# Two stacked non-local attention blocks with batch norm and residual addition

A Trainium2 kernel in Tile, and a series of changes to it. Each change is traced through the code, then its result is given.

`shifted_blocks` works through the eight entries of `ORDER` (four images, two layers), each with nine pairs of two 512-query runs and 18 key tiles. For each key tile TensorE puts scores in a `ps_sc` tile, ScalarE writes their shifted exponentials to an `exp` tile (for the last six key tiles of the last pair, to a part of an `x` tile), TensorE accumulates value products in `self.av`, and VectorE adds the exponentials up for the denominators. The last pair takes its own route: `last_denominators` builds the reciprocals, and `finish` adds the last key tiles by halves, scales, projects, adds the residual and stores. Tile derives the waits between engines from the tile accesses, and the `bufs` counts of the pools bound how far one engine runs ahead. `notes` gathers sums that `check` compares with limits, and `general_blocks` holds a second route that uses row maxima.

## The inputs

The reference program's inputs, by name, type and shape:

~~~text
x: float32 [4, 128, 96, 96]
L0_conv_g_w: float32 [64, 128]
L0_conv_g_b: float32 [64]
L0_conv_theta_w: float32 [64, 128]
L0_conv_theta_b: float32 [64]
L0_conv_phi_w: float32 [64, 128]
L0_conv_phi_b: float32 [64]
L0_conv_W_w: float32 [128, 64]
L0_conv_W_b: float32 [128]
L0_conv_bn_gamma: float32 [128]
L0_conv_bn_beta: float32 [128]
L0_conv_bn_mean: float32 [128]
L0_conv_bn_var: float32 [128]
L1_conv_g_w: float32 [64, 128]
L1_conv_g_b: float32 [64]
L1_conv_theta_w: float32 [64, 128]
L1_conv_theta_b: float32 [64]
L1_conv_phi_w: float32 [64, 128]
L1_conv_phi_b: float32 [64]
L1_conv_W_w: float32 [128, 64]
L1_conv_W_b: float32 [128]
L1_conv_bn_gamma: float32 [128]
L1_conv_bn_beta: float32 [128]
L1_conv_bn_mean: float32 [128]
L1_conv_bn_var: float32 [128]
~~~

## The kernel

This version passes the check below. Parts that the changes do not touch are left out, as marked.

~~~python
from contextlib import ExitStack
import concourse.bass as bass
import concourse.tile as tile
from concourse import mybir
from concourse.bass import ts
from concourse.masks import make_identity
from concourse._compat import with_exitstack
F32 = mybir.dt.float32
I32 = mybir.dt.int32
AF = mybir.ActivationFunctionType
ALU = mybir.AluOpType
AX = mybir.AxisListType
PSUM = bass.MemoryType.PSUM
P = 128
B, C, CI, H, W = 4, 128, 64, 96, 96
HW = H * W
NK = (H // 2) * (W // 2)
QT = 512
NQ = HW // QT
KT = 128
NKT = NK // KT
GT = 6
CC = 4 * W
MC = 384
NMC = NK // MC
BN_EPS = 1e-5
PARAMS = ["g_w", "g_b", "theta_w", "theta_b", "phi_w", "phi_b", "W_w", "W_b",
          "bn_gamma", "bn_beta", "bn_mean", "bn_var"]
PT = 2 * QT
NP = HW // PT
KB = 2
NB = NKT // KB
FIRST = 7
NU = 4
UB = 3
UN = 4 * W
UK = UN // 4
TB = NKT // 2
STEPS = (8, 9, 11, 12, 14, 17, 20, 23)
THETAS = 6
ALONE = (1, 10)
LOADS = (4, 12)
STORE = 3
DRAIN = 15
MIX = 22
FOLDS = (8, 9, 11, 12, 15), (17, 18, 20, 21, 24)
HALVES = (11, 1)
SOON = 8
NORM, PROJECT = (1, 11), (3, 13)
PREPARE = (1, 4, 10)
SQ = 32
EXPS = 5
WARM = (5, 3)
EXTRA = 6
CYCLE = 2 * NB
ORDER = ((0, 0), (1, 0), (0, 1), (2, 0), (1, 1), (3, 0), (2, 1), (3, 1))
SHIFT = 35.0
SUM_MIN, SUM_MAX = 1e-20, 1e30
NEWTON, NEWTON_LOW = 14, 2.0**-20
NEWTONS = (16, 18, 22, 25, 34, 36, 43, 52, 54, 58, 61, 70, 72, 79, 82, 88, 90, 94)
RESIDUAL, GROWTH = 4e-12, 16384.0
@with_exitstack
def shifted_blocks(ctx: ExitStack, tc: tile.TileContext, x: bass.AP, layers, out: bass.AP, flag):
    nc = tc.nc
    const = ctx.enter_context(tc.tile_pool(name="const", bufs=1))
    prep = ctx.enter_context(tc.tile_pool(name="prep", bufs=1))
    xp = ctx.enter_context(tc.tile_pool(name="xp", bufs=3))
    kvp = ctx.enter_context(tc.tile_pool(name="kvp", bufs=2))
    work = ctx.enter_context(tc.tile_pool(name="work", bufs=2))
    rowp = ctx.enter_context(
        tc.tile_pool(name="rowp", bufs=2, space=bass.MemoryType.DRAM)
    )
    ps_sc = ctx.enter_context(tc.tile_pool(name="ps_sc", bufs=2, space=PSUM))
    ps_av = ctx.enter_context(tc.tile_pool(name="ps_av", bufs=1, space=PSUM))
    ps_misc = ctx.enter_context(tc.tile_pool(name="ps_misc", bufs=2, space=PSUM))
# ... lines 76 to 78 left out
    ident = const.tile([P, P], F32, name="ident")
    make_identity(nc, ident)
    eps = const.tile([P, 1], F32, name="eps")
    nc.vector.memset(eps, BN_EPS)
    nshift = const.tile([P, 1], F32, name="nshift")
    nc.vector.memset(nshift, -SHIFT)
    ones = const.tile([P, CI], F32, name="ones")
    nc.vector.memset(ones, 1.0)
    extra = len(ORDER) * NP + 1
    notes = const.tile([P, extra + 2, 2], F32, name="notes")
    nc.vector.memset(notes, 0.0)
    square_rows = const.tile([SQ, P], F32, name="square_rows")
    stage = const.tile([P, NK], F32, name="stage")
    pooled = const.tile([P, UB * UK], F32, name="pooled")
    pooled_g = const.tile([P, 2, UB * UK], F32, name="pooled_g")
    sums = [const.tile([P, 2, UN], F32, name=f"sums_{i}") for i in range(2)]
    parts = const.tile([P, SQ], F32, name="parts")
    nc.vector.memset(parts, 1.0)
    limits = const.tile([P, 2], F32, name="limits")
    for i, limit in enumerate((SUM_MAX, 1.0 / SUM_MIN)):
        nc.vector.memset(limits[:, i : i + 1], limit)
    def new_x(b):
        return xp.tile([C, HW], F32, tag="x", name=f"x_{b}")
    third, used = new_x(2), [5 * HW // 6]
    def slice_of(n):
        used[0] += n
        return third[:, used[0] - n : used[0]]
    def load_part(b, xt, i, n):
        src = x[b].rearrange("c h w -> c (h w)")
        nc.sync.dma_start(out=xt[:, ts(i, HW // n)], in_=src[:, ts(i, HW // n)])
    def load_x(b, n=6):
        xt = new_x(b)
        for i in range(n):
            load_part(b, xt, i, n)
        return xt
    def as_row(src):
        return src.rearrange("(o c) -> o c", o=1)
    def transposed(src, rows, cols, name, ps=None):
        if ps is None:
            ps = ps_misc.tile([P, QT], F32, tag="misc", name=f"{name}_ps")
        nc.tensor.transpose(ps[:cols, :rows], src, ident[:rows, :rows])
        t = const.tile([cols, rows], F32, name=name)
# ... lines 121 to 124 left out
        def step(some):
            for i, j in some:
                nc.vector.transpose(dst[ts(j, SQ), ts(i, SQ)], src[ts(i, SQ), ts(j, SQ)])
        return [lambda n=n: step(squares[n : n + 4]) for n in range(0, len(squares), 4)]
    class Layer:
        def __init__(self, l, p):
            self.l, self.p, self.col = l, p, {}
        def load_gphi(self, engines):
            self.gphi_nat = prep.tile([2 * CI, C], F32, tag="gphi_nat", name=f"gphi_nat_{self.l}")
            for i, key in enumerate(("g", "phi")):
                engines[i].dma_start(out=self.gphi_nat[ts(i, CI), :], in_=self.p[f"{key}_w"])
        def load_theta(self, engine):
            self.theta_nat = prep.tile([CI, C], F32, tag="theta_nat", name=f"theta_nat_{self.l}")
            engine.dma_start(out=self.theta_nat, in_=self.p["theta_w"])
        def load_W(self, engine):
            self.W_nat = slice_of(CI)
            engine.dma_start(out=self.W_nat, in_=self.p["W_w"])
            self.g_b = slice_of(CI)
            engine.dma_start(out=self.g_b, in_=self.p["g_b"].partition_broadcast(C))
        def make_std(self):
            self.std = prep.tile([C, 1], F32, name=f"std_{self.l}")
            nc.scalar.activation(self.std, self.col["bn_var"], AF.Sqrt, bias=eps)
        def make_gphi(self):
            self.gphi = transposed(self.gphi_nat, 2 * CI, C, f"gphiT_{self.l}")
        def make_scale(self):
            self.W_bn = slice_of(CI)
            self.inv = prep.tile([C, 1], F32, name=f"inv_{self.l}")
# ... lines 152 to 154 left out
        def steps_gphi(self):
            self.gphi = const.tile([C, 2 * CI], F32, name=f"gphiT_{self.l}")
            return turned(self.gphi, self.gphi_nat)
        def steps_mixed(self):
            low, high = slice(0, CI), slice(CI, P)
            g, phi = slice(0, CI), slice(CI, 2 * CI)
            m = self.mixed = const.tile([P, 7, CI], F32, name=f"mixed_{self.l}")
            w, theta = self.gphi, self.theta
            sub, add = nc.vector.tensor_sub, nc.vector.tensor_add
            def crossed():
                nc.scalar.copy(m[low, 3, :], theta[high])
                nc.scalar.copy(m[high, 1:3, :], w[low].rearrange("p (i c) -> p i c", i=2))
                nc.scalar.copy(m[high, 5, :], theta[low])
# ... lines 168 to 180 left out
            def crossed_again():
                nc.scalar.copy(m[high, 6, :], m[low, 6, :])
                nc.scalar.copy(m[low, 0, :], m[high, 0, :])
            def last():
                add(m[high, 6, :], m[high, 6, :], w[high, phi])
            return [crossed, lower, upper, crossed_again, last]
        def steps_theta(self):
            self.theta = const.tile([C, CI], F32, name=f"thetaT_{self.l}")
            return turned(self.theta, self.theta_nat)
        def steps_W(self):
            W = self.W = const.tile([2 * CI, C], F32, name=f"WT_{self.l}")
            both = lambda: nc.scalar.copy(W[CI:, :], W[:CI, :])
            return [self.make_scale] + turned_later(W[:CI, :], self) + [both, self.make_shift]
        def make_shift(self):
            nc.vector.tensor_mul(self.g_b, self.g_b, self.W_bn)
            through = prep.tile([C, 1], F32, name=f"through_{self.l}")
            nc.vector.tensor_reduce(through, self.g_b, AX.X, ALU.add)
            shift = const.tile([C, 1], F32, name=f"shift_{self.l}")
# ... lines 199 to 204 left out
        def split_shift(self):
            self.upper, self.lower = (
                const.tile([C, 1], F32, name=f"shift_{self.l}_{i}") for i in range(2)
# ... lines 208 to 213 left out
        def step(n):
            if not made:
                made.extend(turned(dst, layer.W_bn))
            made[n]()
        return [lambda n=n: step(n) for n in range(2)]
    class Fold:
        def __init__(self):
# ... lines 221 to 227 left out
            for l, w in enumerate(ws):
                w.B = const.tile([P, CI], F32, name=f"BT_{l}")
        def own(self, l):
            return ts(l, CI), ts(1 - l, CI)
        def left(self, l):
            return ws[l].W[ts(l, CI), :CI]
        def right(self, l):
            return ws[l].W[ts(l, CI), CI:]
        def squares(self, l):
            A = ws[l].W_bn[:CI, :]
            nc.vector.tensor_tensor(self.square[:CI, :], A, A, op=ALU.mult)
            nc.vector.tensor_reduce(self.total[:CI, l : l + 1], self.square[:CI, :], AX.X, ALU.add)
            nc.scalar.copy(self.X[ts(1 - l, CI), l, :], A)
        def begin(self, name):
            self.pss = two_banks(f"fold_ps_{name}")
        def scale(self):
            ps = self.pss[0][:, :2]
            for h in range(2):
                nc.tensor.matmul(
                    ps[ts(h, CI), :], lhsT=ones[:CI, :], rhs=self.total[:CI, :],
                    start=True, stop=True,
                )
            nc.vector.reciprocal(self.alpha, ps)
# ... lines 251 to 267 left out
        def whole(self, c):
# ... lines 269 to 281 left out
            return step
        def product(self, rhs, to):
            pss = [self.pss[1 - l][:CI, ts(1, CI)] for l in range(2)]
            for l in range(2):
# ... lines 286 to 291 left out
        def first(self):
            self.product(self.right, self.B[:CI])
# ... lines 294 to 304 left out
        def mended(self):
            more = self.X[:CI]
            self.product(lambda l: self.rest[ts(l, CI), :], more)
            nc.vector.tensor_add(self.B[:CI], self.B[:CI], more)
        def keep(self):
            for l, w in enumerate(ws):
                for h in range(2):
                    nc.scalar.copy(w.B[ts(h, CI), :], self.B[:CI, l, :])
# ... lines 313 to 336 left out
        def together(self):
            nc.tensor.matmul(
                self.pss[1][:1, :1], lhsT=ones[:, :1], rhs=ones[:, :1], start=True, stop=True
            )
    def columns(wanted, name, engine, rows=None):
        if rows is None:
            rows = prep.tile([SQ, C], F32, name=f"rows_{name}")
# ... lines 344 to 350 left out
        def make():
            cols = const.tile([C, SQ], F32, name=f"cols_{name}")
# ... lines 353 to 357 left out
    def two_banks(name):
        return [ps_misc.tile([P, QT], F32, tag="misc", name=f"{name}_{i}") for i in range(2)]
    def crosswise(part, take):
        def half(step):
            for c in range(2):
                for i in range(2):
                    out, lhsT, rhs = part(i, ts(i ^ step, CI), c)
                    nc.tensor.matmul(out, lhsT=lhsT, rhs=rhs, start=step == 0, stop=step == 1)
        return (lambda: half(0)), (lambda: half(1)), take
    class Block:
        def __init__(self, xt, w, store, name):
            self.xt, self.w, self.store, self.name = xt, w, store, name
            self.whole, self.gphi = False, stage
        def begin_keys(self):
            name = self.name
            self.phi = kvp.tile([P, NK], F32, tag="phi", name=f"phi_{name}")
            self.gT = kvp.tile([P, NKT, CI], F32, tag="gT", name=f"gT_{name}")
            self.centre = kvp.tile([P, 1], F32, tag="centre", name=f"centre_{name}")
            if not self.whole:
                self.thetas = rowp.tile([P, HW // 2], F32, tag="thetas", name=f"thetas_{name}")
        def keys_of(self, k, c, h):
            if self.whole:
                return self.phi[ts(h, CI), ts(2 * k + c, CI)]
            plane = h if k < TB else 1 - h
            return self.planes()[ts(h, CI), plane, ts(2 * (k % TB) + c, CI)]
        def planes(self):
            return self.phi.rearrange("p (i n) -> p i n", i=2)
        def chunk(self, k, rows):
            first, height, left, width = ((0, 8, 0, 64), (8, 8, 0, 64), (0, 16, 64, 32))[k % 3]
            first += k // 3 * 16
            pixels = self.xt[rows, :].rearrange("p (h w) -> p h w", w=W)
            return pixels[:, first : first + height, left : left + width]
        def pool(self, k, ps):
# ... lines 391 to 396 left out
            )
        def products(self, k, ps, upper=True, lower=True):
            pixels = self.chunk(k, slice(0, P))
            n = pixels.shape[1] // 2
            some = slice(0 if upper else n, 2 * n if lower else n)
            cols = slice(0 if upper else QT // 2, QT if lower else QT // 2)
            for c in range(2):
                nc.tensor.matmul(
                    ps[ts(c, CI), cols], lhsT=self.w.gphi[:, ts(c, CI)],
                    rhs=pixels[:, some, :], start=True, stop=True,
                )
        def banks(self, j):
            name = f"gphi_ps_{self.name}_{j}"
            if j == FIRST - 1:
                ps = ps_av.tile([P, PT], F32, tag="av", name=name)
            elif j % 2 == 0:
                return two_banks(name)
            else:
                ps = ps_sc.tile([P, PT], F32, tag="sc", name=name)
# ... lines 416 to 431 left out
        def chunks(self, j):
            pss = two_banks(f"gphi_ps_{self.name}_{j}")
            def part(i, rows, c):
                return (
                    pss[i][ts(c, CI), :], self.w.gphi[rows, ts(c, CI)],
                    self.chunk(j * KB + i, rows),
                )
            def take():
                for i in range(2):
                    self.pool(j * KB + i, pss[i])
# ... lines 442 to 448 left out
        def centred(self, keys):
            nc.scalar.activation(
                self.phi[CI:, keys], self.gphi[CI:, keys], AF.Identity, bias=self.centre[CI:, :]
            )
        def copied(self, keys):
            nc.scalar.copy(self.phi[:CI, keys], self.phi[CI:, keys])
        def batch(self, j):
            self.centred(ts(j, KB * KT))
            self.copied(ts(j, KB * KT))
# ... lines 458 to 464 left out
    class Unit:
# ... lines 466 to 475 left out
        def columns(self, j):
            return ts(UB * self.u + j, UN)
        def pixels(self, j, rows):
            halves = self.blk.xt[rows, :].rearrange("p (c n) -> p c n", c=2)
            return halves[:, :, self.columns(j)]
        def build(self):
            low, high = slice(0, CI), slice(CI, P)
            one, two = sums
            def load(dst, src):
                return lambda: nc.sync.dma_start(out=dst(), in_=src())
            def add(dst, src):
                return lambda: nc.gpsimd.dma_start(out=dst(), in_=src(), accum_op=ALU.add)
            def x(j, rows):
                return lambda: self.pixels(j, rows)
            def of(tile, rows):
                return lambda: tile[rows]
# ... lines 492 to 507 left out
            ]
        def both(self, *some):
            self.pss = two_banks(f"unit_ps_{self.name}")
            self.A, self.B = (ps[:, :UN] for ps in self.pss)
# ... lines 512 to 516 left out
        def mixed(self, rows, i):
            return self.blk.w.mixed[rows, i, :]
        def part(self, lhsT, rhs, i):
            for c in range(2):
                nc.tensor.matmul(
                    self.pss[i][ts(c, CI), ts(i, UN // 2)], lhsT=lhsT, rhs=rhs[:, c, :],
                    start=True, stop=True,
                )
        def split(self):
            self.pss = two_banks(f"unit_ps_{self.name}")
            high = slice(CI, P)
            self.part(self.mixed(high, 0), self.pixels(0, high)[:, :, : UN // 2], 0)
        def split_rest(self):
            self.part(self.mixed(slice(0, CI), 0), self.half, 1)
        def split_sum(self):
            for i in range(2):
                cols = ts(i, UN // 2)
                nc.scalar.copy(self.s[:, 5, cols], self.pss[i][:, cols])
# ... lines 535 to 540 left out
        def second_sum(self):
            nc.vector.tensor_add(self.s[:, 3, :], self.s[:, 4, :], self.B)
# ... lines 543 to 548 left out
        def third_sum(self):
            nc.vector.tensor_add(self.s[:, 5, :], self.s[:, 5, :], self.A)
            nc.vector.tensor_sub(self.s[:, 2, :], self.s[:, 1, :], self.B)
            nc.vector.tensor_add(self.s[:, 3, :], self.s[:, 3, :], self.s[:, 2, :])
# ... lines 553 to 559 left out
        def fourth_sum(self):
            nc.vector.tensor_add(self.s[:, 1, :], self.s[:, 1, :], self.A)
            nc.vector.tensor_add(self.s[:, 5, :], self.s[:, 0, :], self.B)
# ... lines 563 to 589 left out
        def seventh(self):
            low, high = slice(0, CI), slice(CI, P)
            self.both((self.mixed(low, 5), sums[0][low]), (self.mixed(high, 5), sums[1][high]))
        def seventh_sum(self):
            bias = self.blk.w.col["theta_b"]
# ... lines 595 to 599 left out
        def eighth(self):
            low, high = slice(0, CI), slice(CI, P)
            self.both((self.mixed(low, 6), sums[0][low]), (self.mixed(high, 6), sums[0][high]))
        def eighth_sum(self):
            nc.vector.tensor_sub(self.s[:, 4, :], self.s[:, 4, :], self.A)
# ... lines 605 to 607 left out
        def put_theta(self, j, i):
            nc.sync.dma_start(out=self.blk.thetas[:, self.columns(j)], in_=self.s[:, i, :])
        def pool(self, side, j, i):
            to = pooled if side else pooled_g[:, self.u % 2, :]
            nc.vector.tensor_reduce(
                to[:, ts(j, UK)].rearrange("p (h w) -> p h w", w=W // 2),
                self.s[:, i, :].rearrange("p (h a w b) -> p h w a b", a=2, b=2, w=W // 2),
                AX.XY,
                ALU.max,
            )
        def pools(self):
# ... lines 619 to 622 left out
            ] + (
                [(23, lambda: self.square(0)), (24, lambda: self.square(1))] if self.u % 2 else []
            ) + ([(23, self.centring), (26, self.spread)] if self.u == 0 else [(24, self.spread)])
        def centring(self):
            centre = self.blk.centre
# ... lines 628 to 640 left out
        def mix(self):
            self.pss = two_banks(f"mix_ps_{self.name}")
            for c in range(2):
                for side in range(2):
                    nc.tensor.matmul(
                        self.pss[side][ts(c, CI), : UB * UK],
                        lhsT=self.blk.w.W[ts(side, CI), :CI],
                        rhs=pooled_g[ts(side, CI), c, :], start=True, stop=True,
                    )
        def take_mix(self):
# ... lines 651 to 661 left out
    class Pair:
        def __init__(self, blk, p, number):
            self.blk, self.p, self.number = blk, p, number
            self.name = f"{blk.name}_{p}"
            self.es = {}
            self.last = number == len(ORDER) * NP - 1
            self.folded = not blk.whole and number < late
        def weights(self, h, c):
            rows = ts(h, CI)
            if self.blk.whole:
                return self.blk.w.W[rows, ts(c, CI)]
            return self.blk.w.B[rows, :] if c else ident[rows, rows]
        def runs(self, full):
            if self.blk.whole:
                return full[:, ts(self.p, PT)].rearrange("p (r n) -> p r n", r=2)
            return full.rearrange("p (r n) -> p r n", r=2)[:, :, ts(self.p, QT)]
        def theta(self, ps):
            for h in range(2):
                nc.tensor.matmul(
                    ps[ts(h, CI), :], lhsT=self.blk.w.theta,
                    rhs=self.runs(self.blk.xt)[:, h, :], start=True, stop=True,
                )
        def load_theta(self):
            self.th = work.tile([P, QT], F32, tag="theta", name=f"theta_{self.name}", bufs=2)
            nc.sync.dma_start(out=self.th, in_=self.blk.thetas[:, ts(self.p, QT)])
        def theta_alone(self):
            pss = two_banks(f"theta_ps_{self.name}")
            def make():
                for c in range(2):
                    for r in range(2):
                        nc.tensor.matmul(
                            pss[r][ts(c, CI), :], lhsT=self.blk.w.theta[ts(r, CI), :],
                            rhs=self.runs(self.blk.xt)[ts(r, CI), c, :],
                            start=True, stop=True,
                        )
            def take():
                self.take_theta(pss[0])
                nc.vector.tensor_add(self.th, self.th, pss[1])
            return make, take
        def take_theta(self, ps):
            if self.number == 2:
                self.th = slice_of(QT)
            else:
                self.th = work.tile([P, QT], F32, tag="theta", name=f"theta_{self.name}", bufs=2)
            nc.scalar.activation(self.th, ps, AF.Identity, bias=self.blk.w.col["theta_b"])
        def scores(self, k, rowwise=False):
            ps = ps_sc.tile([P, PT], F32, tag="sc", name=f"sc_{self.name}_{k}")
            for i in range(4):
                h, c = divmod(i, 2) if rowwise else (i % 2, i // 2)
                nc.tensor.matmul(
                    ps[ts(c, CI), ts(h, QT)], lhsT=self.blk.keys_of(k, c, h),
                    rhs=self.th[ts(h, CI), :], start=True, stop=True,
                )
            if self.last and k >= NKT - EXTRA:
                if k == NKT - EXTRA:
                    self.extra = new_x("exps")
                e = self.extra[:, ts(k - NKT + EXTRA, PT)]
            else:
                e = work.tile([P, PT], F32, tag="exp", name=f"exp_{self.name}_{k}", bufs=EXPS)
            nc.scalar.activation(e, ps, AF.Exp, bias=nshift)
            self.es[k] = e
        def add_up(self, k):
            e = self.es[k]
            if k == 1:
                self.sum = work.tile([P, PT], F32, tag="sum", name=f"sum_{self.name}")
                nc.vector.tensor_add(self.sum, self.es[0], e)
            elif k > 1 and not (self.last and k == NKT - 1):
                nc.vector.tensor_add(self.sum, self.sum, e)
        def values(self, k):
            if k == 0:
                self.av = ps_av.tile([P, PT], F32, tag="av", name=f"av_{self.name}")
            e = self.es[k]
            for h in range(2):
                for r in range(2):
                    nc.tensor.matmul(
                        self.av[ts(h, CI), ts(r, QT)], lhsT=self.blk.gT[ts(r, CI), k, :],
                        rhs=e[ts(r, CI), ts(h, QT)],
                        start=(k == 0), stop=(k == NKT - 1),
                    )
            if k == NKT - 1 and not self.last:
                self.halves = work.tile([P, PT], F32, tag="halves", name=f"halves_{self.name}")
                nc.scalar.copy(self.halves, self.av)
        def half_values(self, k, i):
            n, e = QT // 2, self.es[k]
            for h in range(2):
                for r in range(2):
                    nc.tensor.matmul(
                        self.av[ts(h, CI), r * QT + i * n : r * QT + (i + 1) * n],
                        lhsT=self.blk.gT[ts(r, CI), k, :],
                        rhs=e[ts(r, CI), h * QT + i * n : h * QT + (i + 1) * n],
                        start=False, stop=(k == NKT - 1 and i == 1),
                    )
        def last_denominators(self):
            n = QT // 2
            self.rc = self.sum[:, :QT]
            own, other = self.rc[:, :n], self.rc[:, n:]
            den = ps_sc.tile([P, PT], F32, tag="sc", name="den_last_ps")[:, :n]
            for part in (self.sum, self.es[NKT - 1]):
                for i in range(2):
                    for h in range(2):
                        nc.tensor.matmul(
                            den[ts(2 * h + i, SQ), :], lhsT=ones[:, :SQ],
                            rhs=part[:, ts(h, QT)].rearrange(
                                "p (k q n) -> p q k n", q=2, n=P
                            )[:, i],
                            start=part is self.sum, stop=part is not self.sum,
                        )
            for k in range(n // P):
                nc.vector.reciprocal(own[:, ts(k, P)], den[:, ts(k, P)])
            nc.vector.tensor_reduce(notes[:, self.number, :1], den, AX.X, ALU.add)
            for k in range(n // P):
                cols = ts(k, P)
                nc.scalar.activation(
                    other[:, cols], own[:, cols], AF.Identity,
                    accum_out=notes[:, self.number + k, 1:],
                )
                for h in range(2):
                    even, odd = (slice(q * SQ, (q + 1) * SQ) for q in (2 * h, 2 * h + 1))
                    nc.scalar.copy(other[even, cols], own[odd, cols])
                    nc.gpsimd.tensor_copy(own[odd, cols], own[even, cols])
        def folds(self):
            low, high, n = slice(0, CI), slice(CI, P), QT // 2
            quads = [(i, i ^ 1, i % 2) for i in range(P // SQ)]
            folded = lambda: self.sum[:, :n]
            def cross():
                self.turned = work.tile(
                    [P, QT], F32, tag="turned", name=f"turned_{self.name}", bufs=1
                )
                nc.sync.dma_start(out=self.turned[low], in_=self.sum[high, :QT])
# ... lines 791 to 808 left out
            def turn():
# ... lines 810 to 814 left out
                both = work.tile([P, 2, SQ], F32, tag="both", name=f"both_{self.name}", bufs=1)
                nc.vector.transpose(both[:, 0, :], parts)
                nc.vector.reciprocal(both[:, 1, :], both[:, 0, :])
                nc.vector.tensor_reduce(notes[:, self.number, :], both, AX.X, ALU.add)
                self.rc = self.halves[:, QT:]
                row = rowp.tile([2, QT], F32, tag="row", name=f"row_{self.name}")
                for i in range(P // SQ):
                    nc.sync.dma_start(
                        out=row[i // 2 : i // 2 + 1, ts(i % 2, n)].rearrange(
                            "o (b k) -> o b k", k=SQ
                        ),
                        in_=both[i * SQ : i * SQ + m, 1, :],
                    )
                for h in range(2):
# ... lines 829 to 833 left out
        def turn(self, h):
            if h == 0:
                self.turned = work.tile(
                    [P, QT], F32, tag="turned", name=f"turned_{self.name}", bufs=1
                )
            nc.vector.transpose(self.turned, self.sum[:, ts(h, QT)])
# ... lines 840 to 843 left out
        def invert(self):
            four = square_rows.rearrange("p (k q) -> p k q", q=SQ)
            both = work.tile([P, 2, SQ], F32, tag="both", name=f"both_{self.name}", bufs=1)[:SQ]
            for k in range(P // SQ):
                nc.vector.transpose(four[:, k, :], parts[ts(k, SQ), :])
            nc.vector.tensor_reduce(
                both[:, 0, :], four.rearrange("p k q -> p q k"), AX.X, ALU.add
            )
            nc.vector.reciprocal(both[:, 1, :], both[:, 0, :])
            nc.vector.tensor_reduce(notes[:SQ, self.number, :], both, AX.X, ALU.add)
            self.rc = self.halves[:, QT:]
            rows = stage[CI : CI + 4, : QT // 2]
            nc.sync.dma_start(
                out=rows.rearrange("r (b k) -> r b k", k=SQ), in_=both[:, 1, :]
            )
            for i in range(4):
# ... lines 860 to 863 left out
        def add_halves(self):
            self.y = self.halves[:, :QT]
            if self.number < late:
                nc.gpsimd.dma_start(out=self.y, in_=self.halves[:, QT:], accum_op=ALU.add)
            else:
                nc.vector.tensor_add(self.y, self.y, self.halves[:, QT:])
        def normalise(self):
            nc.vector.tensor_mul(self.y, self.y, self.rc)
        def multiply(self):
            self.pss = two_banks(f"W_ps_{self.name}")
            n = QT // 2
            if self.folded:
                for c in range(2):
                    for h in range(2):
                        nc.tensor.matmul(
                            self.pss[h][ts(c, CI), :n], lhsT=self.blk.w.B[ts(h, CI), :],
                            rhs=self.y[ts(h, CI), ts(c, n)], start=True, stop=True,
                        )
                return
            for c in range(2):
                for h in range(2):
                    nc.tensor.matmul(
                        self.pss[h][ts(c, CI), :], lhsT=self.weights(h, c),
                        rhs=self.y[ts(h, CI), :], start=True, stop=True,
                    )
        def add_top(self):
# ... lines 890 to 895 left out
        def add(self):
            here = self.runs(self.blk.xt)
            w, n = self.blk.w, QT // 2
            if self.folded:
# ... lines 900 to 903 left out
                for c in range(2):
# ... lines 905 to 908 left out
                    )
            elif self.number < late:
                for h in range(2):
                    nc.scalar.activation(
# ... lines 913 to 918 left out
                )
            else:
                for h in range(2):
                    dst = here[:, h, :]
# ... lines 923 to 926 left out
        def put(self):
            if self.blk.store is not None:
                nc.sync.dma_start(out=self.runs(self.blk.store), in_=self.runs(self.blk.xt))
        def finish(self, check, result):
            n = QT // 2
            y = work.tile([P, PT], F32, tag="halves", name=f"halves_{self.name}")
            rc = self.rc.rearrange("p (q k n) -> p k q n", q=2, n=P)
            pss = [
                ps_sc.tile([P, PT], F32, tag="sc", name=f"W_ps_{self.name}_{i}").rearrange(
                    "p (h n) -> p h n", h=2
                )[:, :, :n] for i in range(2)
            ]
            def part(full, i):
                return self.runs(full)[:, :, ts(i, n)]
            for i in range(2):
                for k in range(NKT - 4, NKT):
                    self.half_values(k, i)
            for i in range(2):
                for r in range(2):
                    here = [
                        t[:, r * QT + i * n : r * QT + (i + 1) * n].rearrange(
                            "p (q n) -> p q n", n=P
                        ) for t in (y, self.av)
                    ]
                    nc.vector.tensor_mul(*here, rc[:, i])
                if i == 0:
                    check()
            for i in range(2):
                for r in range(2):
                    for c in range(2):
                        for h in range(2):
                            nc.tensor.matmul(
                                pss[i][ts(c, CI), h, :], lhsT=self.weights(h, c),
                                rhs=y[ts(h, CI), r * QT + i * n : r * QT + (i + 1) * n],
                                start=r == 0, stop=r == 1,
                            )
            for i in range(2):
                here = part(self.blk.xt, i)
                nc.vector.scalar_tensor_tensor(
                    here, pss[i], self.blk.w.shift, here, op0=ALU.add, op1=ALU.add
                )
                nc.sync.dma_start(out=part(self.blk.store, i), in_=here)
            result()
    def thetas(both):
        pss = two_banks(f"theta_ps_{both[0].name}")
        def part(i, rows, c):
            pair = both[i]
            return (
                pss[i][ts(c, CI), :], pair.blk.w.theta[rows, :],
                pair.runs(pair.blk.xt[rows, :])[:, c, :],
            )
        def take():
            for i in range(2):
                both[i].take_theta(pss[i])
        return crosswise(part, take)
    ws = [Layer(l, p) for l, p in enumerate(layers)]
    ws[0].load_gphi((nc.scalar, nc.sync))
# ... lines 984 to 989 left out
    nc.scalar.preload_act_table(AF.Sqrt)
    rest = ("bn_gamma", "bn_beta", "bn_mean", "W_b")
    other_cols = columns(
        [(w, key) for w in ws for key in rest] + [(ws[1], "theta_b")], "other", nc.sync
    )
    ws[0].load_W(nc.sync)
    blocks = []
    for b, l in ORDER:
        store = out[b].rearrange("c h w -> c (h w)") if l else None
        blocks.append(Block(None, ws[l], store, f"{b}_{l}"))
    def set_x(n):
        blocks[n].xt = xs[ORDER[n][0]]
    def begin(n):
        blocks[n].begin_keys()
    late = len(blocks) * NP - 2
    blocks[0].whole = True
    pairs = [Pair(blk, p, n * NP + p) for n, blk in enumerate(blocks) for p in range(NP)]
    total = len(pairs) * NB
    warm = ps_av.tile([P, PT], F32, tag="av", name="warm_ps")
    def busy(n):
        for i in range(n):
            nc.tensor.matmul(warm[:, :P], lhsT=ident, rhs=ident, start=True, stop=True)
    set_x(0)
    begin(0)
# ... lines 1014 to 1022 left out
    for j in range(1, FIRST):
        if j == 1:
            for i in range(KB):
                b0.pool(KB + i, second_batch[i])
            first_cols()
        else:
            b0.pooled(j)
        if j == 1:
            th = ps_sc.tile([P, PT], F32, tag="sc", name="theta_ps_0")[:, :QT]
            pairs[0].theta(th)
        if j == 3:
            pairs[0].take_theta(th)
# ... lines 1035 to 1044 left out
    def then(t, step):
        after[t] = after.get(t, []) + [step]
    fold = Fold()
    made = {}
    def part(w, what, i):
        if i == 0:
            made[w.l, what] = getattr(w, f"steps_{what}")()
        made[w.l, what][i]()
    def parts_of(w, what, times):
        for i, t in enumerate(times):
            then(t, lambda i=i: part(w, what, i))
    for i, step in enumerate(ws[0].steps_mixed()):
        then(3 + i, step)
# ... lines 1058 to 1066 left out
    parts_of(ws[1], "gphi", slow[:4])
    parts_of(ws[1], "theta", slow[4:6])
    parts_of(ws[1], "mixed", slow[6:])
    keys = {3 * j: (0, FIRST + j) for j in range(NB - FIRST)}
    squares = {0: [(1, 2)], 1: [(1, 3)], 5: [(2, k) for k in range(4)]}
    stages, tails, mixes, units = {}, {}, {}, {}
    def later(t, step):
        tails.setdefault(t, []).append(step)
    for n in range(1, len(blocks)):
# ... lines 1076 to 1078 left out
        for u in range(NU):
            unit, cycle = Unit(blocks[n], u), first + u * CYCLE
            units[n, u] = unit
            for i, t in enumerate(STEPS):
                assert cycle + t not in stages
                stages[cycle + t] = (unit, i)
            for i, step in unit.build() + unit.pools():
# ... lines 1086 to 1094 left out
    ends = {
        1: (1,), total - 3: (NKT - 8,), total - 2: (NKT - 7,), total - 1: (NKT - 6,), total: (),
    }
    def is_free(t):
        q, s = 2 * (t // CYCLE), t % CYCLE
        return not (
            t in stages or t in mixes or t in keys or t - 1 in keys or t in (THETAS, THETAS + 1)
            or (0 < q < NP - 1 and s in ALONE) or (q and s in PROJECT)
        )
# ... lines 1104 to 1212 left out
    good = const.tile([P, 2], F32, name="good")
    def check():
        nc.vector.tensor_reduce(good, notes.rearrange("p n w -> p w n"), AX.X, ALU.add)
        nc.vector.tensor_tensor(good, good, limits, op=ALU.is_le)
# ... lines 1217 to 1225 left out
def general_blocks(ctx: ExitStack, tc: tile.TileContext, x: bass.AP, layers, out: bass.AP):
    nc = tc.nc
    const = ctx.enter_context(tc.tile_pool(name="const", bufs=1))
    prep = ctx.enter_context(tc.tile_pool(name="prep", bufs=2))
    xp = ctx.enter_context(tc.tile_pool(name="xp", bufs=2))
    yp = ctx.enter_context(tc.tile_pool(name="yp", bufs=1))
    kvp = ctx.enter_context(tc.tile_pool(name="kvp", bufs=2))
    work = ctx.enter_context(tc.tile_pool(name="work", bufs=3))
    ps_max = ctx.enter_context(tc.tile_pool(name="ps_max", bufs=3, space=PSUM))
    ps_sc = ctx.enter_context(tc.tile_pool(name="ps_sc", bufs=2, space=PSUM))
    ps_av = ctx.enter_context(tc.tile_pool(name="ps_av", bufs=2, space=PSUM))
    ps_misc = ctx.enter_context(tc.tile_pool(name="ps_misc", bufs=1, space=PSUM))
    ident = const.tile([P, P], F32, name="ident")
    make_identity(nc, ident)
    eps = const.tile([P, 1], F32, name="eps")
    nc.vector.memset(eps, BN_EPS)
    def load_x(b):
        xt = xp.tile([C, HW], F32, tag="x", name=f"x_{b}")
# ... lines 1244 to 1248 left out
    def as_column(src):
        return src.rearrange("(c o) -> c o", o=1)
    def column(src, name):
        t = const.tile([src.shape[0], 1], F32, name=name)
        nc.gpsimd.dma_start(out=t, in_=as_column(src))
        return t
    def transposed(src, rows, cols, name):
        ps = ps_misc.tile([P, QT], F32, tag="misc", name=f"{name}_ps")
        nc.tensor.transpose(ps[:cols, :rows], src, ident[:rows, :rows])
        t = const.tile([cols, rows], F32, name=name)
        nc.vector.tensor_copy(t, ps[:cols, :rows])
        return t
    def load_layer(l, p):
        w = {}
        for name, pair in (("theta", ("theta", "theta")), ("gphi", ("g", "phi"))):
            nat = prep.tile([2 * CI, C], F32, tag="wnat", name=f"{name}_nat_{l}")
            bias = const.tile([2 * CI, 1], F32, name=f"{name}_b_{l}")
# ... lines 1266 to 1275 left out
        std = const.tile([C, 1], F32, name=f"std_{l}")
        nc.scalar.activation(std, var, AF.Sqrt, bias=eps)
        inv = const.tile([C, 1], F32, name=f"inv_{l}")
        nc.vector.reciprocal(inv, std)
        nc.vector.tensor_mul(inv, inv, gamma)
        shift = const.tile([C, 1], F32, name=f"shift_{l}")
# ... lines 1282 to 1284 left out
        W_nat = prep.tile([C, CI], F32, tag="Wnat", name=f"W_nat_{l}")
        nc.gpsimd.dma_start(out=W_nat, in_=p["W_w"])
        W_bn = prep.tile([C, CI], F32, tag="Wbn", name=f"W_bn_{l}")
# ... lines 1288 to 1290 left out
    def keys_and_values(xt, w, name):
        gphi = kvp.tile([P, NK], F32, tag="gphi", name=f"gphi_{name}")
        phi1 = kvp.tile([CI + 1, NK], F32, tag="phi1", name=f"phi1_{name}")
        gT = kvp.tile([P, NKT, 2 * CI], F32, tag="gT", name=f"gT_{name}")
        nc.gpsimd.memset(phi1[CI:, :], 1.0)
        nc.gpsimd.memset(gT[:, :, CI:], 1.0)
        def pooled(r):
            ps = ps_sc.tile([P, QT], F32, tag="sc", name=f"gphi_ps_{name}_{r}")
# ... lines 1299 to 1301 left out
            full = work.tile([P, CC], F32, tag="full", name=f"full_{name}_{r}")
            nc.scalar.activation(full, ps[:, :CC], AF.Identity, bias=w["gphi_b"])
            half = work.tile([P, CC // 2], F32, tag="half", name=f"half_{name}_{r}")
# ... lines 1305 to 1312 left out
        def spread(i):
            keys = ts(i, GT * KT)
            nc.scalar.copy(phi1[:CI, keys], gphi[CI:, keys])
            ps = ps_max.tile([P, QT], F32, tag="mx", name=f"gT_ps_{name}_{i}")
# ... lines 1317 to 1331 left out
    def stage1(xt, w, phis, name):
        th = work.tile([P, QT], F32, tag="theta", name=f"theta_{name}")
        mx = work.tile([P, QT // P, NMC], F32, tag="mxs", name=f"mx_{name}")
        nm = work.tile([P, QT // P], F32, tag="nm", name=f"nm_{name}")
        def theta():
            ps = ps_misc.tile([P, QT], F32, tag="misc", name=f"theta_ps_{name}")
            nc.tensor.matmul(ps, lhsT=w["theta"], rhs=xt, start=True, stop=True)
            nc.scalar.activation(th, ps, AF.Identity, bias=w["theta_b"])
        def pair(a, c):
            pss = []
            for h in range(2):
                ps = ps_max.tile([P, QT], F32, tag="mx", name=f"max_ps_{name}_{a}_{c + h}")
# ... lines 1344 to 1355 left out
        def negmax():
            nc.vector.tensor_reduce(nm, mx, AX.X, ALU.max, negate=True)
        def row():
            ps = ps_misc.tile([P, QT], F32, tag="misc", name=f"m_ps_{name}")
# ... lines 1360 to 1371 left out
    def finish(av, xt, w, dst, store, name):
        rc = work.tile([CI, QT], F32, tag="rc", name=f"rc_{name}")
        y = work.tile([CI, QT], F32, tag="y", name=f"y_{name}")
        def recip(i):
            nc.vector.reciprocal(rc[:, ts(i, P)], av[CI:, ts(i, P)])
        def norm():
            nc.vector.tensor_mul(y, av[:CI, :], rc)
        def project():
            ps = ps_misc.tile([P, QT], F32, tag="misc", name=f"W_ps_{name}")
            nc.tensor.matmul(ps, lhsT=w["W"], rhs=y, start=True, stop=True)
            nc.vector.scalar_tensor_tensor(
                dst, ps, w["shift"], xt, op0=ALU.add, op1=ALU.add
            )
            if store is not None:
                nc.gpsimd.dma_start(out=store, in_=dst)
        steps = {i: (lambda i=i: recip(i)) for i in range(QT // P)}
        steps[QT // P] = norm
        steps[QT // P + 2] = project
        return steps
    def run(steps):
        for s in sorted(steps):
            steps[s]()
    def stage2(th, phi1, gT, hooks, name):
        av = ps_av.tile([P, QT], F32, tag="av", name=f"av_{name}")
        es = {}
        def scores(k):
            ps = ps_sc.tile([P, QT], F32, tag="sc", name=f"sc_{name}_{k}")
# ... lines 1399 to 1401 left out
            e = work.tile([P, QT], F32, tag="exp", name=f"exp_{name}_{k}", bufs=4)
# ... lines 1403 to 1415 left out
    def block(xt, w, yt, store, name):
# ... lines 1417 to 1421 left out
        for i in range(NQ):
# ... lines 1423 to 1431 left out
            else:
                dst = work.tile([C, QT], F32, tag="out", name=f"out_{tag}")
# ... lines 1434 to 1439 left out
    for b in range(B):
        nxt = load_x(b + 1) if b + 1 < B else None
        yt = yp.tile([C, HW], F32, tag="y1", name=f"y1_{b}")
# ... lines 1443 to 1445 left out
def nonlocal_blocks(tc: tile.TileContext, x: bass.AP, layers, out: bass.AP):
    with tc.tile_pool(name="flag", bufs=1) as pool:
        flag = pool.tile([1, 1], I32, name="flag")
# ... lines 1449 to 1452 left out
_INS = ["x"] + [f"L{l}_conv_{p}" for l in range(2) for p in PARAMS]
_OUTS = [((B, C, H, W), "float32")]
def kernel(**inputs):
# ... lines 1456 to 1462 left out
    for name in _INS:
        a = _np.ascontiguousarray(inputs[name])
        arrays[f"in_{name}_dram"] = a
        args[name] = nc.dram_tensor(f"in_{name}_dram", a.shape, _mybir.dt.from_np(a.dtype), kind="ExternalInput").ap()
    outs = []
    for i, (shape, dtype) in enumerate(_OUTS):
        dt = _mybir.dt.from_np(_np.dtype(dtype))
        outs.append(nc.dram_tensor(f"out_{i}_dram", shape, dt, kind="ExternalOutput").ap())
# ... lines 1471 to 1477 left out
~~~

## The check

Each version is built for the chip and then run in the instruction-level simulator with its race detector on. The run must end, and the outputs must be finite and agree with the reference within bounds. A version can fail by a data race (a PSUM bank conflict among them), a semaphore race, a deadlock, NaN or inf, wrong values, a read of memory that it has not written, or a refusal by the build. The simulator fills memory that was never written with NaN and refuses most reads of bytes that still belong to an earlier tile. Tile gives a tile its slot at its first write; tiles of one tag take their slots in the order in which the code first writes them, while other ready work may be reordered; a deadlock over slots is found when the kernel is built.

## Change 1, to the kernel above

~~~diff
--- before.py
+++ after.py
@@ -743,13 +743,18 @@
                 nc.scalar.copy(self.halves, self.av)
         def half_values(self, k, i):
             n, e = QT // 2, self.es[k]
+            late = i == 1 and k >= NKT - 4
+            if late and k == NKT - 4:
+                self.rest = two_banks(f"rest_{self.name}")
             for h in range(2):
                 for r in range(2):
+                    own = self.av[:, r * QT + i * n : r * QT + (i + 1) * n]
                     nc.tensor.matmul(
-                        self.av[ts(h, CI), r * QT + i * n : r * QT + (i + 1) * n],
+                        (self.rest[r][:, :n] if late else own)[ts(h, CI), :],
                         lhsT=self.blk.gT[ts(r, CI), k, :],
                         rhs=e[ts(r, CI), h * QT + i * n : h * QT + (i + 1) * n],
-                        start=False, stop=(k == NKT - 1 and i == 1),
+                        start=late and k == NKT - 4,
+                        stop=k == NKT - 1,
                     )
         def last_denominators(self):
             n = QT // 2
@@ -930,6 +935,7 @@
         def finish(self, check, result):
             n = QT // 2
             y = work.tile([P, PT], F32, tag="halves", name=f"halves_{self.name}")
+            end = work.tile([P, QT], F32, tag="theta", name=f"end_{self.name}", bufs=2)
             rc = self.rc.rearrange("p (q k n) -> p k q n", q=2, n=P)
             pss = [
                 ps_sc.tile([P, PT], F32, tag="sc", name=f"W_ps_{self.name}_{i}").rearrange(
@@ -938,29 +944,37 @@
             ]
             def part(full, i):
                 return self.runs(full)[:, :, ts(i, n)]
-            for i in range(2):
-                for k in range(NKT - 4, NKT):
-                    self.half_values(k, i)
-            for i in range(2):
+            def scale(i, sources, to):
                 for r in range(2):
                     here = [
-                        t[:, r * QT + i * n : r * QT + (i + 1) * n].rearrange(
-                            "p (q n) -> p q n", n=P
-                        ) for t in (y, self.av)
+                        t.rearrange("p (q n) -> p q n", n=P)
+                        for t in (to[:, r * n : (r + 1) * n], sources[r])
                     ]
                     nc.vector.tensor_mul(*here, rc[:, i])
-                if i == 0:
-                    check()
-            for i in range(2):
-                for r in range(2):
+            def products(i, y, rs, start, stop):
+                for r in rs:
                     for c in range(2):
                         for h in range(2):
                             nc.tensor.matmul(
                                 pss[i][ts(c, CI), h, :], lhsT=self.weights(h, c),
-                                rhs=y[ts(h, CI), r * QT + i * n : r * QT + (i + 1) * n],
-                                start=r == 0, stop=r == 1,
+                                rhs=y[ts(h, CI), r * n : (r + 1) * n],
+                                start=start and r == 0, stop=stop and r == 1,
                             )
-            for i in range(2):
+            both = range(2)
+            own = [[self.av[:, r * QT + i * n : r * QT + (i + 1) * n] for r in both] for i in both]
+            for k in range(NKT - 4, NKT):
+                self.half_values(k, 0)
+            for i in both:
+                scale(i, own[i], y[:, ts(i, QT)])
+            check()
+            for k in range(NKT - 4, NKT - 1):
+                self.half_values(k, 1)
+            products(0, y[:, :QT], both, True, True)
+            self.half_values(NKT - 1, 1)
+            products(1, y[:, QT:], both, True, False)
+            scale(1, [t[:, :n] for t in self.rest], end)
+            products(1, end, both, False, True)
+            for i in both:
                 here = part(self.blk.xt, i)
                 nc.vector.scalar_tensor_tensor(
                     here, pss[i], self.blk.w.shift, here, op0=ALU.add, op1=ALU.add
~~~

For the last pair, the change sums the i = 1 half of the last four key tiles in two new PSUM tiles, self.rest, and adds both shares in pss[1]. Two things are to be checked: whether self.av and self.rest together count every key tile once and pss[1] keeps its first share, and whether self.rest and end get slots under misc and theta without a deadlock.

In `half_values` the local `late` is true for `i == 1 and k >= NKT - 4`, so for tiles 14 to 17. Those four go to `self.rest[r]`, opened at k = 14 and closed at k = 17. Lower tiles, and all of i = 0, stay in `self.av`. In both places r picks a bank and h picks 64 partitions. By the PSUM page of the Trainium skill a start clears bits only in its own bank and quadrants, so no other sum is touched. `products(1, y[:, QT:], both, True, False)` opens each region of `pss[1]` at r = 0. The call with `end` passes start as False, and nothing between them writes `pss[1]`. Every tile counts once and the first share stays.

`two_banks` asks for both misc slots. The printed lines of `check`, which is called before the first write of `self.rest`, use no PSUM, and misc tiles filled earlier serve work that reads nothing `finish` writes, so their release waits for nothing here. Under theta, with `bufs=2`, the last pair's `self.th` holds one slot. `end` takes that of the preceding pair, whose readers are that pair's own score matmuls. No wait leads back to `finish`.

Verdict: it passes the check.

Result: the version passed the check.

## Change 2, to the kernel above

~~~diff
--- before.py
+++ after.py
@@ -728,6 +728,10 @@
             elif k > 1 and not (self.last and k == NKT - 1):
                 nc.vector.tensor_add(self.sum, self.sum, e)
         def values(self, k):
+            if self.last:
+                for i in range(2):
+                    self.half_values(k, i)
+                return
             if k == 0:
                 self.av = ps_av.tile([P, PT], F32, tag="av", name=f"av_{self.name}")
             e = self.es[k]
@@ -738,18 +742,20 @@
                         rhs=e[ts(r, CI), ts(h, QT)],
                         start=(k == 0), stop=(k == NKT - 1),
                     )
-            if k == NKT - 1 and not self.last:
+            if k == NKT - 1:
                 self.halves = work.tile([P, PT], F32, tag="halves", name=f"halves_{self.name}")
                 nc.scalar.copy(self.halves, self.av)
         def half_values(self, k, i):
             n, e = QT // 2, self.es[k]
+            if k == 0 and i == 0:
+                self.av = ps_av.tile([P, PT], F32, tag="av", name=f"av_{self.name}")
             for h in range(2):
                 for r in range(2):
                     nc.tensor.matmul(
-                        self.av[ts(h, CI), r * QT + i * n : r * QT + (i + 1) * n],
+                        self.av[ts(h, CI), i * QT + r * n : i * QT + (r + 1) * n],
                         lhsT=self.blk.gT[ts(r, CI), k, :],
                         rhs=e[ts(r, CI), h * QT + i * n : h * QT + (i + 1) * n],
-                        start=False, stop=(k == NKT - 1 and i == 1),
+                        start=(k == 0), stop=(k == NKT - 1),
                     )
         def last_denominators(self):
             n = QT // 2
@@ -944,7 +950,7 @@
             for i in range(2):
                 for r in range(2):
                     here = [
-                        t[:, r * QT + i * n : r * QT + (i + 1) * n].rearrange(
+                        t[:, i * QT + r * n : i * QT + (r + 1) * n].rearrange(
                             "p (q n) -> p q n", n=P
                         ) for t in (y, self.av)
                     ]
@@ -957,7 +963,7 @@
                         for h in range(2):
                             nc.tensor.matmul(
                                 pss[i][ts(c, CI), h, :], lhsT=self.weights(h, c),
-                                rhs=y[ts(h, CI), r * QT + i * n : r * QT + (i + 1) * n],
+                                rhs=y[ts(h, CI), i * QT + r * n : i * QT + (r + 1) * n],
                                 start=r == 0, stop=r == 1,
                             )
             for i in range(2):
~~~

The change accumulates all key tiles of the last pair through half_values, with each i in one bank of self.av and the two r side by side in it. Two things are to be checked: whether both r sums in a bank keep their k = 0 products under start=(k == 0), and whether every access to the last pair's self.av and y in finish uses the i * QT + r * n order.

In bank i, r = 0 owns columns 0 to 255 and r = 1 columns 256 to 511, on the same partitions of h. At k = 0 both matmuls start. The start of r = 1 clears the written-bits of the whole bank over those quadrants, so at k = 1 the r = 0 sum is overwritten and loses its first product. That is one fault. In `finish` the `tensor_mul` operands and the `rhs` of the projection all use `i * QT + r * n`, so the order there is consistent.

The new layout breaks earlier. `lhsT=self.blk.gT[ts(r, CI), k, :]` lies at partitions 0 for r = 0 and 64 for r = 1, which are two row tiles of the array. For h = 0, i = 0 both write partitions 0 to 63 of the first bank of `self.av`. They stand back to back in the PE stream, with no semaphore wait between them. The Trainium skill's PSUM page says different row tiles may not write one bank and quadrant at the same time, and program order alone does not keep them apart.

This pair is the first two matmuls of k = 0, while the lost product needs k = 1. The two writes race.

Verdict: it fails with a data race.

Result: the version failed with a data race.

~~~text
PsumBankConflict: PSUM bank conflict (core 0): PE WRITE(av_3_1_8_22309) and the earlier PE WRITE(av_3_1_8_22309) both use PSUM bank 4, partitions 0-31, and nothing orders them: the earlier instruction is PE instruction #11653 and engine PE is only synchronized with PE instructions through #11644. PSUM collision: two Tensor Engine matmuls from different row tiles (stationary operands at SBUF partitions 0 and 64, tiling mode 64x64) write the same PSUM bank quadrant (partitions 0-63 and 0-63) without ordering. The PE array runs different row tiles of one tiling mode concurrently; on trn2 this is NRT error 1004 (PSUM_COLLISION) at 4 or more fp32 columns per matmul and silently wrong sums at 1-2 columns. Order the two with a semaphore wait, or put them on different banks. (neuron-cc's scheduler fences such pairs, in a pass concourse does not run; Tile serializes the accesses to each PSUM bank.)
[cut]
~~~

## Change 3, to the kernel above

~~~diff
--- before.py
+++ after.py
@@ -738,18 +738,20 @@
                         rhs=e[ts(r, CI), ts(h, QT)],
                         start=(k == 0), stop=(k == NKT - 1),
                     )
-            if k == NKT - 1 and not self.last:
+            if k == NKT - 1:
                 self.halves = work.tile([P, PT], F32, tag="halves", name=f"halves_{self.name}")
                 nc.scalar.copy(self.halves, self.av)
         def half_values(self, k, i):
             n, e = QT // 2, self.es[k]
+            if k == 0 and i == 0:
+                self.av = ps_av.tile([P, PT], F32, tag="av", name=f"av_{self.name}")
             for h in range(2):
                 for r in range(2):
                     nc.tensor.matmul(
-                        self.av[ts(h, CI), r * QT + i * n : r * QT + (i + 1) * n],
+                        self.av[ts(h, CI), i * QT + r * n : i * QT + (r + 1) * n],
                         lhsT=self.blk.gT[ts(r, CI), k, :],
                         rhs=e[ts(r, CI), h * QT + i * n : h * QT + (i + 1) * n],
-                        start=False, stop=(k == NKT - 1 and i == 1),
+                        start=(k == 0), stop=(k == NKT - 1),
                     )
         def last_denominators(self):
             n = QT // 2
@@ -944,7 +946,7 @@
             for i in range(2):
                 for r in range(2):
                     here = [
-                        t[:, r * QT + i * n : r * QT + (i + 1) * n].rearrange(
+                        t[:, i * QT + r * n : i * QT + (r + 1) * n].rearrange(
                             "p (q n) -> p q n", n=P
                         ) for t in (y, self.av)
                     ]
@@ -957,7 +959,7 @@
                         for h in range(2):
                             nc.tensor.matmul(
                                 pss[i][ts(c, CI), h, :], lhsT=self.weights(h, c),
-                                rhs=y[ts(h, CI), r * QT + i * n : r * QT + (i + 1) * n],
+                                rhs=y[ts(h, CI), i * QT + r * n : i * QT + (r + 1) * n],
                                 start=r == 0, stop=r == 1,
                             )
             for i in range(2):
~~~

The change makes half_values and finish address self.av and y by i * QT + r * n, and lets half_values open its own sums at k = 0. Two things are to be checked: whether values and half_values put the same queries of the last pair in the same columns of self.av, and whether the start flags leave one unbroken sum over all key tiles.

`values` still writes `self.av[ts(h, CI), ts(r, QT)]`: r picks the bank, and query half i lies at column i * 256 inside it. `half_values` now writes `i * QT + r * n`: i picks the bank. The sums for (r = 0, i = 1) and (r = 1, i = 0) therefore change places between the two routines, which would spoil values. As for the flags, `values` opens both banks at k = 0, and `finish` calls `half_values` with k from 14 to 17, where `start=(k == 0)` is False. No sum is reopened.

A third place decides. Within one call, h = 0 and i = 0, r = 0 writes partitions 0 to 63, columns 0 to 255, and r = 1 the same partitions, columns 256 to 511: one 2 KiB bank. Their stationary operands `self.blk.gT[ts(r, CI), k, :]` start at partitions 0 and 64, so they are different row tiles. The PSUM page of the Trainium skill forbids such writes to one bank and quadrant at the same time. The two follow each other on PE with no wait between.

The swapped columns would show only in the finished output; the collision comes in the first call, as a data race.

Verdict: it fails with a data race.

Result: the version failed with a data race.

~~~text
PsumBankConflict: PSUM bank conflict (core 0): PE WRITE(av_3_1_8_22309) and the earlier PE WRITE(av_3_1_8_22309) both use PSUM bank 4, partitions 0-31, and nothing orders them: the earlier instruction is PE instruction #11769 and engine PE is only synchronized with PE instructions through #11748. PSUM collision: two Tensor Engine matmuls from different row tiles (stationary operands at SBUF partitions 0 and 64, tiling mode 64x64) write the same PSUM bank quadrant (partitions 0-63 and 0-63) without ordering. The PE array runs different row tiles of one tiling mode concurrently; on trn2 this is NRT error 1004 (PSUM_COLLISION) at 4 or more fp32 columns per matmul and silently wrong sums at 1-2 columns. Order the two with a semaphore wait, or put them on different banks. (neuron-cc's scheduler fences such pairs, in a pass concourse does not run; Tile serializes the accesses to each PSUM bank.)
[cut]
~~~

## Change 4, to the kernel above

~~~diff
--- before.py
+++ after.py
@@ -712,12 +712,7 @@
                     ps[ts(c, CI), ts(h, QT)], lhsT=self.blk.keys_of(k, c, h),
                     rhs=self.th[ts(h, CI), :], start=True, stop=True,
                 )
-            if self.last and k >= NKT - EXTRA:
-                if k == NKT - EXTRA:
-                    self.extra = new_x("exps")
-                e = self.extra[:, ts(k - NKT + EXTRA, PT)]
-            else:
-                e = work.tile([P, PT], F32, tag="exp", name=f"exp_{self.name}_{k}", bufs=EXPS)
+            e = work.tile([P, PT], F32, tag="exp", name=f"exp_{self.name}_{k}", bufs=EXPS)
             nc.scalar.activation(e, ps, AF.Exp, bias=nshift)
             self.es[k] = e
         def add_up(self, k):
~~~

The change drops self.extra, so the last pair's final exponentials take slots of the exp tag like all others. Two things are to be checked: whether each exp slot the last pair needs is released by reads that do not wait for a later scores call, and whether es[NKT - 4] to es[NKT - 1] can all stay held until half_values and last_denominators have read them.

Tag `exp` has `bufs=EXPS`, five slots, so `es[k]` takes the slot of the tile five before it. The readers of `es[k]` are `add_up(k)`, which needs `self.sum` of lower tiles, and the value matmuls, which need `self.av` and `gT`. None of them reads an exponential of a higher k, except that `add_up(1)` reads `es[0]` together with `es[1]`, whose slot comes from the preceding pair. Only the activation in `scores` needs the slot; the score matmuls write a `ps_sc` tile. Each wait therefore leads to a lower k or to an earlier pair, and never to a later `scores` call.

`finish` defers only k = 14 to 17, and `last_denominators` reads `es[NKT - 1]`, which is k = 17. Tiles 13 to 17 are the last five of the tag, because `self.last` marks the final pair, so all five may stay held with no further tile asking for a slot. The slot for k = 17 comes from k = 12, which neither `finish` nor `last_denominators` reads. The new tiles have the same `[P, PT]` shape, so `e[ts(r, CI), ...]` and `part[:, ts(h, QT)]` address them unchanged.

Verdict: it passes the check.

Result: the version passed the check.

## Change 5, to the kernel above

~~~diff
--- before.py
+++ after.py
@@ -761,9 +761,7 @@
                     for h in range(2):
                         nc.tensor.matmul(
                             den[ts(2 * h + i, SQ), :], lhsT=ones[:, :SQ],
-                            rhs=part[:, ts(h, QT)].rearrange(
-                                "p (k q n) -> p q k n", q=2, n=P
-                            )[:, i],
+                            rhs=part[:, h * QT + i * n : h * QT + (i + 1) * n],
                             start=part is self.sum, stop=part is not self.sum,
                         )
             for k in range(n // P):
~~~

The change feeds the den matmuls of last_denominators a contiguous run of QT // 2 columns for each i, instead of alternating blocks of P columns. Two things are to be checked: whether the reciprocals in rc, read in finish as "p (q k n) -> p k q n", stand at the queries they multiply, and whether self.sum and self.es[NKT - 1] add the same queries in den.

With n = 256, the den matmul for (h, i) now fills quadrant 2h + i with queries i * 256 + m at column m. The reciprocals go to `own`, and the copies between quadrants then put the i = 0 values of each h in `own` and the i = 1 values in `other`. Position (q, k, n) of `rc` therefore holds query q * 256 + k * 128 + n.

`finish` takes `rc[:, i]` after "p (q k n) -> p k q n", so query half i is multiplied by k = i, for q = 0 and 1. Block q of `self.av` there holds query i * 256 + q * 128 + n, but the factor belongs to query q * 256 + i * 128 + n. They agree only where i equals q. Queries 128 to 255 get the reciprocals of 256 to 383, and the other way round.

In den itself, `self.sum` and `self.es[NKT - 1]` pass through the same slice for each h and i, so they add the same queries and each denominator is complete. The denominators stand in the wrong columns: half the queries of the last pair are divided by another query's exponential sum, and the output is wrong.

Verdict: it gives wrong values.

Result: the version gave wrong values.

~~~text
output 0 (4, 128, 96, 96): relative error 5.370e+05 (under 2e-2 is asked for); farthest at (3, 120, 92, 51): -1007160768.0 for -10.262125968933105
~~~
